# A change to a kernel

A Trainium2 kernel in raw Bass. Each change is traced through the code before it is run; then its result is given, and at the end why.

## The inputs

The reference program's inputs, by name, type and shape:

~~~text
L0_attn_inp: float32 [4, 2048, 512]
L0_attn_W_in: float32 [512, 2048]
L0_attn_conv_w: float32 [4, 1, 1024]
L0_attn_conv_b: float32 [1024]
L0_attn_W_x: float32 [1024, 32]
L0_attn_W_dt: float32 [1024, 1024]
L0_attn_b_dt: float32 [1024]
L0_attn_W_out: float32 [1024, 512]
L0_attn_A: float32 [1024, 16]
L0_attn_D: float32 [1024]
L0_ffn_W_r: float32 [512, 512]
L0_ffn_W_k: float32 [512, 512]
L0_ffn_W_v: float32 [512, 512]
L0_ffn_mu_r: float32 [512]
L0_ffn_mu_k: float32 [512]
~~~

## The kernel

This version passes the check below. Parts that the changes do not touch are left out, as marked.

~~~python
from contextlib import ExitStack
import concourse.bass as bass
from concourse import mybir
F32 = mybir.dt.float32
F32R = mybir.dt.float32r
ALU = mybir.AluOpType
ACT = mybir.ActivationFunctionType
P = 128
BATCH, SEQ, DM = 4, 2048, 512
DI, DS, KC = 1024, 16, 4
EPS = 1e-5
NB = DM // P
ND = DI // P
PAD_L, PAD_R = 1, 2
FT = 512
FJ = FT // P
FC = SEQ // FT
NX = FC
T = 256
TJ = T // P
TH = T + PAD_L + PAD_R
MC = SEQ // T
SG = 4
SD = 2
NG = DS // SG
NU = NG * ND
NC = 4
NH = 8
NM = 4
NL = 4
NA = 3
NP = 3
ROW = SEQ + PAD_L + PAD_R
def ffn_phase(nc, name, x_in, w_r, w_k, w_v, mu_r, mu_k, out, ahead, hT_pad=None):
# ... lines 35 to 37 left out
    with ExitStack() as ctx:
        def sb(n, shape, dt=F32):
            return ctx.enter_context(nc.sbuf_tensor(f"{name}_{n}", shape, dt))
        def sem(n):
            return ctx.enter_context(nc.semaphore(f"{name}_{n}"))
        ident = sb("ident", [P, P])
# ... lines 44 to 75 left out
        ps_kr = [ctx.enter_context(nc.psum_tensor(f"{name}_ps_kr{n}", [P, 512], F32)) for n in range(2)]
        ps_v = [ctx.enter_context(nc.psum_tensor(f"{name}_ps_v{n}", [P, 512], F32)) for n in range(FJ)]
        ps_t = [ctx.enter_context(nc.psum_tensor(f"{name}_ps_t{n}", [P, 512], F32)) for n in range(2)]
# ... lines 79 to 125 left out
        W_ORDER = (1, 0, 2)
        def groups(nth, of=range(NB)):
            return [(NB * nth + o, W_ORDER[nth], o) for o in of]
        def over_chunks(eng, prologue, body):
            if prologue:
                prologue()
            with eng.Fori(0, BATCH - 1) as b:
                for c in range(FC):
                    body(b, c, FC * b + c, 0)
            for c in range(FC):
                body(BATCH - 1, c, FC * (BATCH - 1) + c, FC - c)
        def norms_before_2(i, left):
            return 2 * i + 3 - {1: 2, 2: 1}.get(left, 0)
# ... lines 139 to 199 left out
            def power(which, k):
                pool.wait_ge(s_ve, k + 1)
                nc.gpsimd.tensor_tensor(rstd[:, which], ve[:, which], half[:, :], ALU.pow).then_inc(s_rs, 1)
            def shift(i, slot):
                pool.wait_ge(s_tc, NB * (i + 1))
                pool.wait_ge(s_prev, i + 1)
                pool.wait_ge(s_xr, i)
                nc.gpsimd.tensor_tensor(dsh[:, :, :], xhT[:, slot, :, 1:FT + 1], xhT[:, slot, :, 0:FT],
                                        ALU.subtract).then_inc(s_dsh, 1)
            def first_shift():
                pool.wait_ge(s_prev, 1)
                for f in range(NB):
                    pool.wait_ge(s_tc, f + 1)
                    nc.gpsimd.tensor_tensor(dsh[:, f, :], xhT[:, 0, f, 1:FT + 1], xhT[:, 0, f, 0:FT],
                                            ALU.subtract).then_inc(s_dsh0, 1)
            def prologue():
                power(0, 0)
                first_shift()
                power(0, 1)
                shift(1, 1)
                power(0, 2)
            def body(b, c, i, left):
                if left == 0 or left > 2:
                    shift(i + 2, c % 2)
                if mixer:
                    power(1, norms_before_2(i, left))
                if left == 0 or left > 3:
                    power(0, norms_before_2(i, left) + 1 if mixer else i + 3)
            over_chunks(pool, prologue, body)
        @block.scalar
        def _(act):
            def copy_weights(nth, of=range(NB)):
                for g, n, o in groups(nth, of):
                    act.wait_ge(s_wt, g + 1)
                    nc.scalar.activation(w_hi[:, n, o, :], ps_t[o % 2][:, :], ACT.Copy).then_inc(s_wh, 1)
            def first_high_xk():
                for f in range(NB):
                    act.wait_ge(s_mk, f + 1)
                    nc.scalar.activation(xk_hi[:, f, :], mix[:, f, :], ACT.Copy).then_inc(s_hi0, 1)
            def copy_xhT(i, slot, seq_start):
                if not (isinstance(i, int) and i < 2):
                    act.wait_ge(s_xr, i - 1)
                if seq_start:
                    nc.scalar.activation(xhT[:, slot, :, 0], ident[:, 0:NB], ACT.Copy, scale=0.0).then_inc(s_prev, 1)
                else:
                    act.wait_ge(s_tc, NB * i)
                    nc.scalar.activation(xhT[:, slot, :, 0], xhT[:, 1 - slot, :, FT], ACT.Copy).then_inc(s_prev, 1)
                for f in range(NB):
                    act.wait_ge(s_t, NB * i + f + 1)
                    nc.scalar.activation(xhT[:, slot, f, 1:FT + 1], ps_t[f % 2][:, :], ACT.Copy).then_inc(s_tc, 1)
            def high_xk(i):
                if not (isinstance(i, int) and i == 0):
                    act.wait_ge(s_kr, 2 * NB * i - NB)
                act.wait_ge(s_mk, NB * (i + 1))
                nc.scalar.activation(xk_hi[:, :, :], mix[:, :, :], ACT.Copy).then_inc(s_hi, 1)
            def high_xr(i):
                if not (isinstance(i, int) and i == 0):
                    act.wait_ge(s_kr, 2 * NB * i)
                act.wait_ge(s_mr, NB * (i + 1))
                nc.scalar.activation(xr_hi[:, :, :], mix[:, :, :], ACT.Copy).then_inc(s_hi, 1)
            def copy_k(i, tiles=range(NB)):
                for d in tiles:
                    act.wait_ge(s_kr, 2 * NB * i + d + 1)
                    nc.scalar.activation(ka[:, d, :], ps_kr[d % 2][:, :], ACT.Relu).then_inc(s_kre, 1)
                    act.wait_ge(s_kre, 2 * NB * i + d + 1)
                    nc.scalar.activation(ka[:, d, :], ka[:, d, :], ACT.Square).then_inc(s_sq, 1)
                    act.wait_ge(s_sq, NB * i + d + 1)
                    nc.scalar.activation(ka_hi[:, d, :], ka[:, d, :], ACT.Copy).then_inc(s_relu, 1)
            def copy_r(i, tiles):
                if not (isinstance(i, int) and i == 0):
                    act.wait_ge(s_x1, FJ * i)
                for j in tiles:
                    act.wait_ge(s_kr, 2 * NB * i + NB + j + 1)
                    nc.scalar.activation(rt[:, j, :], ps_kr[j % 2][:, :], ACT.Tanh, scale=0.5).then_inc(s_kre, 1)
            def second_norm(i, c):
                act.wait_ge(s_nb, i + 1)
                for j in range(FJ):
                    nc.scalar.activation(h2[:, j, :], x[c][:, j, :], ACT.Identity, bias=shift2[:, j:j + 1],
                                         scale=rstd[:, 1, j:j + 1]).then_inc(s_h2, 1)
            def add_second_norm(i, c):
                for j in range(FJ):
                    ins = nc.scalar.activation(x[c][:, j, :], x[c][:, j, :], ACT.Identity, bias=shift2[:, j:j + 1],
                                               scale=gain2[:, j:j + 1])
                ins.then_inc(s_xs, 1)
            def copy_h2T(i, blocks):
                for f in blocks:
                    act.wait_ge(s_t2, NB * i + f + 1)
                    nc.scalar.activation(h2T[:, f, 0:FT], ps_t[f % 2][:, :], ACT.Copy).then_inc(s_t2c, 1)
            def prologue():
                act.wait_ge(s_id, 3)
                copy_weights(0)
                copy_xhT(0, 0, True)
                first_high_xk()
                copy_weights(1, range(2))
                high_xr(0)
                copy_k(0, range(2))
                copy_weights(1, range(2, NB))
                copy_k(0, range(2, NB))
                copy_weights(2)
                copy_xhT(1, 1, False)
                high_xk(1)
                copy_r(0, range(FJ))
                high_xr(1)
# ... lines 303 to 328 left out
        def _(dve):
            V = nc.vector
            def moments(src, j):
                V.bn_stats(out=stats[:, j, :], in_=src[:, j, :]).then_inc(s_st, 1)
            def statistics(which, k):
                st = 2 * FJ * k
                dve.wait_ge(s_st, st + FJ)
                V.memset(mark[:, :], 0.0)
                for j in range(FJ):
                    V.bn_aggr(out=mv[:, which, j, :], in_=stats[:, j, :]).then_inc(s_st, 1)
                dve.wait_ge(s_st, st + 2 * FJ)
                V.tensor_scalar(ve[:, which], mv[:, which, :, 1], EPS, None, ALU.add).then_inc(s_ve, 1)
                dve.wait_ge(s_rs, k + 1)
            def norm(which, src, dst, k, done, before):
                for j in range(FJ):
                    moments(src, j)
                statistics(which, k)
                before()
                for j in range(FJ):
                    V.tensor_scalar(dst[:, j, :], src[:, j, :], mv[:, which, j, 0:1], rstd[:, which, j:j + 1],
                                    ALU.subtract, ALU.mult).then_inc(done, 1)
            def norm1(i, slot, k, nth):
                dve.wait_ge(s_x[slot], 16 * nth)
                def free():
                    if not (isinstance(i, int) and i == 0):
                        dve.wait_ge(s_t, NB * i)
                norm(0, x[slot], hx, k, s_hx, free)
            def mixed(i, slot, n, lo, hi, done, low):
# ... lines 357 to 364 left out
                for f in range(NB):
                    V.scalar_tensor_tensor(out=mix[:, f, :], in0=dsh[:, f, :], scalar=mu[:, n, f:f + 1],
                                           in1=xhT[:, slot, f, 0:FT], op0=ALU.mult, op1=ALU.add).then_inc(done, 1)
                dve.wait_ge(s_hi, 2 * i + 1 - n)
                V.tensor_tensor(lo[:, :, :], mix[:, :, :], hi[:, :, :].bitcast(F32), ALU.subtract).then_inc(low, 1)
            def mixed_k(i, slot):
                mixed(i, slot, 1, xk_lo, xk_hi, s_mk, s_xk)
            def mixed_r(i, slot):
                mixed(i, slot, 0, xr_lo, xr_hi, s_mr, s_xr)
            def split_k(i):
                for d in range(NB):
                    dve.wait_ge(s_relu, NB * i + d + 1)
                    V.tensor_tensor(ka_lo[:, d, :], ka[:, d, :], ka_hi[:, d, :].bitcast(F32),
                                    ALU.subtract).then_inc(s_ka, 1)
            def centre(half):
                for c in range(2 * half, 2 * half + 2):
                    dve.wait_ge(s_mean, c + 1)
                    for f in range(NB):
                        w = ahead.w_in[:, f, 512 * c:512 * (c + 1)]
                        ins = V.tensor_tensor(w, w, ps_kr[c % 2][:, :], ALU.subtract)
                    ins.then_inc(s_cen, 1)
            def split_weights(nth, of=range(NB)):
                for g, n, o in groups(nth, of):
                    dve.wait_ge(s_wh, g + 1)
                    V.tensor_tensor(w_lo[:, n, o, :], ps_t[o % 2][:, :], w_hi[:, n, o, :].bitcast(F32),
                                    ALU.subtract).then_inc(s_wc, 1)
            def first_mixed_k():
                dve.wait_ge(s_mu, 2 * 16)
                for f in range(NB):
                    dve.wait_ge(s_dsh0, f + 1)
                    V.scalar_tensor_tensor(out=mix[:, f, :], in0=dsh[:, f, :], scalar=mu[:, 1, f:f + 1],
                                           in1=xhT[:, 0, f, 0:FT], op0=ALU.mult, op1=ALU.add).then_inc(s_mk, 1)
                for f in range(NB):
                    dve.wait_ge(s_hi0, f + 1)
                    ins = V.tensor_tensor(xk_lo[:, f, :], mix[:, f, :], xk_hi[:, f, :].bitcast(F32), ALU.subtract)
                ins.then_inc(s_xk, 1)
# ... lines 401 to 412 left out
            def body(b, c, i, left):
                if mixer and left == 1:
                    centre(0)
                for j in range(FJ):
                    dve.wait_ge(s_v, FJ * i + j + 1)
                    dve.wait_ge(s_kre, 2 * NB * i + NB + j + 1)
                    V.scalar_tensor_tensor(out=rt[:, j, :], in0=rt[:, j, :], scalar=1.0, in1=ps_v[j][:, :],
                                           op0=ALU.add, op1=ALU.mult).then_inc(s_vt, 1)
                    dve.wait_ge(s_vt, FJ * i + j + 1)
                    V.scalar_tensor_tensor(out=x[c][:, j, :], in0=rt[:, j, :], scalar=0.25, in1=x[c][:, j, :],
                                           op0=ALU.mult, op1=ALU.add).then_inc(s_x1, 1)
                    if mixer:
                        dve.wait_ge(s_x1, FJ * i + j + 1)
                        moments(x[c], j)
                if mixer:
# ... lines 428 to 430 left out
                    V.scalar_tensor_tensor(out=shift2[:, :], in0=mv[:, 1, :, 0], scalar=-1.0, in1=rstd[:, 1],
                                           op0=ALU.mult, op1=ALU.mult)
                    V.tensor_scalar(gain2[:, :], rstd[:, 1], 1.0, None, ALU.add).then_inc(s_nb, 1)
                if mixer and left == 1:
                    centre(1)
# ... lines 436 to 446 left out
        def _(pe):
            M = nc.tensor
            def turn_weights(nth, of=range(NB)):
                for g, n, c in groups(nth, of):
                    if c == 0:
                        pe.wait_ge(s_w[n], 16)
                    if c >= 2 or nth == 2:
                        pe.wait_ge(s_wc, g - 1)
                    elif nth == 1:
                        pe.wait_ge(s_tc, NB - 1 + c)
                    for o in range(NB):
                        ins = M.transpose(ps_t[c % 2][:, o * P:(o + 1) * P],
                                          w_nat[n][:, o, c * P:(c + 1) * P], ident[:, :])
                    ins.then_inc(s_wt, 1)
            def turn(i, src, ready, done, copied_before, blocks=range(NB)):
                pe.wait_ge(ready, FJ * (i + 1))
                for f in blocks:
                    copied_before(f)
                    for j in range(FJ):
                        ins = M.transpose(ps_t[f % 2][:, j * P:(j + 1) * P], src[:, j, f * P:(f + 1) * P], ident[:, :])
                    ins.then_inc(done, 1)
            def turn1(i):
                def bank(f):
                    if f >= 2:
                        pe.wait_ge(s_tc, NB * i + f - 1)
                    elif isinstance(i, int) and i < 2:
                        pe.wait_ge(s_wc, (2 * i + 1) * NB - 1 + f)
                    elif mixer and not (isinstance(i, int) and i < 3):
                        pe.wait_ge(s_t2c, NB * (i - 2))
                    else:
                        pe.wait_ge(s_tc, NB * i)
                turn(i, hx, s_hx, s_t, bank)
            def turn2(i, blocks=range(NB)):
                def bank(f):
                    if f >= 2:
                        pe.wait_ge(s_t2c, NB * i + f - 1)
                    elif isinstance(i, int) and i >= BATCH * FC - 2:
                        pe.wait_ge(s_tc, NB * BATCH * FC)
                        if i == BATCH * FC - 1:
                            pe.wait_ge(s_t2c, NB * i)
                    else:
                        pe.wait_ge(s_tc, NB * (i + 3))
                turn(i, h2, s_h2, s_t2, bank, blocks)
            def bank_free(n, first):
                if not (first and n < 2):
                    pe.wait_ge(s_kre, n - 1)
            def split_product(ps, terms):
                last = len(terms) - 1
                for n, (a_hi, a_lo, b_hi, b_lo) in enumerate(terms):
                    M.matmul(ps, a_hi, b_lo, start=(n == 0), stop=False)
                    M.matmul(ps, a_hi, b_hi, start=False, stop=False)
                    ins = M.matmul(ps, a_lo, b_hi, start=False, stop=(n == last))
                return ins
            def k_products(i, tiles=range(NB)):
                pe.wait_ge(s_xk, i + 1)
                for d in tiles:
                    bank_free(2 * NB * i + d, isinstance(i, int) and i == 0 and d < 2)
                    o = slice(d * P, (d + 1) * P)
                    ins = split_product(ps_kr[d % 2][:, :], [
                        (w_hi[:, 1, f, o], w_lo[:, 1, f, o], xk_hi[:, f, :], xk_lo[:, f, :]) for f in range(NB)])
                    ins.then_inc(s_kr, 1)
            def r_products(i, tiles=range(FJ)):
                pe.wait_ge(s_xr, i + 1)
                for j in tiles:
                    bank_free(2 * NB * i + NB + j, False)
                    t = slice(j * P, (j + 1) * P)
                    ins = split_product(ps_kr[j % 2][:, :], [
                        (xr_hi[:, f, t], xr_lo[:, f, t], w_hi[:, 0, f, :], w_lo[:, 0, f, :]) for f in range(NB)])
                    ins.then_inc(s_kr, 1)
            def v_products(i, c):
                pe.wait_ge(s_ka, NB * (i + 1))
                if c == 0:
                    pe.wait_ge(s_xk, i + 2)
                else:
                    pe.wait_ge(s_vt, FJ * i)
                for j in range(FJ):
                    t = slice(j * P, (j + 1) * P)
                    ins = split_product(ps_v[j][:, :], [
                        (ka_hi[:, d, t], ka_lo[:, d, t], w_hi[:, 2, d, :], w_lo[:, 2, d, :]) for d in range(NB)])
                    ins.then_inc(s_v, 1)
            def prologue():
                pe.wait_ge(s_id, 3)
                turn_weights(0)
                turn1(0)
                turn_weights(1, range(2))
                k_products(0, range(2))
                turn_weights(1, range(2, NB))
                k_products(0, range(2, NB))
                turn_weights(2)
                turn1(1)
                r_products(0)
            def w_in_means(half):
                for c in range(2 * half, 2 * half + 2):
                    if half:
                        pe.wait_ge(s_cen, c - 1)
                    for f in range(NB):
                        ins = M.matmul(ps_kr[c % 2][:, :], mean_w[:, :], ahead.w_in[:, f, 512 * c:512 * (c + 1)],
                                       start=(f == 0), stop=(f == NB - 1))
                    ins.then_inc(s_mean, 1)
# ... lines 546 to 566 left out
def bcast(ap, n):
    return ap.unsqueeze(1).to_broadcast([ap.shape[0], n, ap.shape[1]])
def mixer_phase(nc, hT_pad, xs_in, ahead, w_dt, w_out, w_k, mu_r, mu_k, bc_dram, out):
    xs_v = xs_in.rearrange("b (c j p) d -> (b c) p j d", c=MC, p=P)
    out_v = out.rearrange("b (c j p) d -> (b c) p j d", c=MC, p=P)
    LAST = BATCH * MC - 1
    with ExitStack() as ctx:
        def sb(n, shape):
            return ctx.enter_context(nc.sbuf_tensor(f"mx_{n}", shape, F32))
        def sem(n):
            return ctx.enter_context(nc.semaphore(f"mx_{n}"))
        ident = sb("ident", [P, P])
# ... lines 579 to 581 left out
        cw, cb, bdt, d_sb, a_sb = ahead.cw, ahead.cb, ahead.bdt, ahead.d, ahead.a
# ... lines 583 to 593 left out
        hc = sb("hc", [P, NC, SD, T])
        hp = sb("hp", [P, NH, SG - SD, T])
        xo = sb("xo", [P, TJ, DM])
        ps_y = [ctx.enter_context(nc.psum_tensor(f"mx_ps_y{n}", [P, 512], F32)) for n in range(2)]
        ps_da = [ctx.enter_context(nc.psum_tensor(f"mx_ps_da{n}", [P, SD, T], F32)) for n in range(NA)]
        ps_m = [ctx.enter_context(nc.psum_tensor(f"mx_ps_m{n}", [P, 512], F32)) for n in range(NP)]
# ... lines 600 to 612 left out
        s_u = sem("u_ready")
# ... lines 614 to 622 left out
        s_du = sem("du_ready")
        s_m1 = sem("dbu_ready")
        s_da = sem("da_ready")
        s_sc = sem("scanned")
        s_kd = sem("psum_state_kept")
        s_st = sem("sbuf_state_kept")
        s_m2 = sem("psum_states_times_c")
        s_pr = sem("sbuf_states_times_c")
        s_rc = sem("psum_states_summed")
        s_r = sem("sbuf_states_summed")
        s_zc = sem("z_copied")
        s_zs = sem("z_silu")
        s_yd = sem("yd_ready")
        s_ya = sem("last_state_added")
        s_g = sem("gated")
        s_x = sem("xs_loaded")
        s_o = sem("out_ready")
        s_out = ahead.s_x2
        s_rst = sem("state_zeroed")
        block = ctx.enter_context(nc.Block())
        IN_AT = [NG * b - NU - 9 for b in range(ND)]
        GATE_AT = [NG * b - 11 for b in range(ND)]
        BC_AT = [-10]
        DT_AT = [NG * b - 8 for b in range(ND)]
        U_SILU_AT = [2 * NG * k - NU - 3 for k in range(ND // 2)]
        Z_SILU_AT = [2 * NG * k - 3 for k in range(ND // 2)]
        YG_AT = [NG * b + NG + 5 for b in range(ND)]
        OUT_AT = [NU + 2, NU + 3, NU + 6, NU + 7, NU + 11, NU + 14, NU + 15, NU + 18]
        OUT_PARTS = len(OUT_AT) // TJ
        LAST_OUT_AT = [24, 26]
        EVAC_AT = [NU + 9, NU + 20]
        TAPS, ZCOPY, COPY = 1, 1, 2
        RELU, EXP, LOG, ADD = 2, 2, 3, 4
        KEEP_LAG, SUMC_LAG, SUM_LAG = 1, 3, 4
        TIMES = list(range(0, NU - NG, 2)) + list(range(NU - NG, NU))
        TIMES_AT = [n + 4 if n < NU - NG else n + 3 for n in TIMES]
        EARLIEST = IN_AT[0]
        DA_BANK = [p % NA for p in range(2 * NU - 1)] + [1]
        def is0(i):
            return isinstance(i, int) and i == 0
        def due(units, n, i, lag=0):
            shifts = [s for s in (2, 1, 0, -1) if not isinstance(i, int) or 0 <= i + s <= LAST]
            return [(b, s) for s in shifts for b, at in enumerate(units) if at + lag == n - NU * s]
        def due_before(units, n, lag=0):
            return [(b, c) for c in (1, 0) for b, at in enumerate(units) if at + lag + NU * c == n]
        def due_after(units, n, lag=0):
            return [b for b, at in enumerate(units) if at + lag == NU + n]
        def m_bank(b):
            return ps_m[b % 2]
        def in_bank(b):
            return ps_m[(b + 1) % 2]
        ps_c = ps_m[2]
        def over_chunks(eng, prologue, body, sequence=None, epilogue=None):
            if prologue:
                prologue()
            if sequence:
                sequence(0)
# ... lines 680 to 693 left out
        def _(sp):
            def load_hT(b, c, par):
                sp.dma_start(hT[par][:, :, :], hT_pad[:, :, bass.ds(ROW * b + T * c, TH)]).then_inc(s_ht[par], 16)
            def spread(g, dst, done, first):
                rows = bc_dram[first + SG * g:first + SG * (g + 1), :].rearrange("s t -> (s t)")
                sp.dma_start(dst[:, g].rearrange("p s t -> p (s t)"),
                             rows.unsqueeze(0).to_broadcast([P, SG * T])).then_inc(done[g], 16)
            def store_bc(i):
                sp.wait_ge(s_bc, 16 * (i + 1))
                sp.dma_start(bc_dram[:, :], bc[:, :]).then_inc(s_bcd, 16)
            def store_out(i):
                sp.wait_ge(s_o, TJ * (i + 1))
                sp.dma_start(out_v[i], xo[:, :, :]).then_inc(s_out, 16)
# ... lines 707 to 736 left out
            def last_pair(b):
                for par in range(2):
                    chunk(MC * b + MC - 2 + par, par, b + 1, par)
# ... lines 740 to 750 left out
            for c in range(MC - 1):
                chunk(MC * (BATCH - 1) + c, c % 2, BATCH - 1, c + 2)
            sp.wait_ge(s_pz, ND * (LAST + 1))
            sp.dma_start(ahead.tokens(0), out.rearrange("b (c j p) d -> (b c) p j d", c=FC, p=P)[0]).then_inc(ahead.s_x0, 16)
            sp.dma_start(ahead.tokens(1), w_k.rearrange("(o p) c -> p o c", p=P)).then_inc(ahead.s_wk, 16)
            for n, m in enumerate((mu_r, mu_k)):
                sp.dma_start(ahead.mu[:, n, :], m.rearrange("(o p) -> p o", p=P),
                             allow_slow_non_contiguous=True).then_inc(ahead.s_mu, 16)
            store_out(LAST - 1)
            sp.wait_ge(s_out, 16 * LAST)
            sp.dma_start(xo[:, :, :], xs_v[LAST]).then_inc(s_x, 16)
            store_out(LAST)
        @block.gpsimd
        def _(pool):
            G = nc.gpsimd
            G.memset(ident[:, :], 0.0).then_inc(s_id, 1)
            pool.wait_ge(s_id, 1)
            G.affine_select(out=ident[:, :], in_=ident[:, :], compare_op=ALU.not_equal, fill=1.0,
                            base=0, pattern=[[-1, P]], channel_multiplier=1).then_inc(s_id, 1)
            def add_log(c, b):
                d = dl[:, b % NL, :]
                pool.wait_ge(s_sp, ND * c + (b + 1))
                G.tensor_tensor(d, d, en[:, b % 2, :], ALU.add).then_inc(s_dl, 1)
            def times_c(c, n):
                b, g = divmod(n, NG)
                k = 1 if b == ND - 1 else 2
                if b == 0:
                    for m in range(k):
                        pool.wait_ge(s_cl[g + m], 16 * (c + 1))
                h = hp[:, n % NH:n % NH + k, :, :]
                pool.wait_ge(s_st, NU * c + (n + k))
                G.tensor_tensor(h, h, cs[:, g:g + k, SD:SG, :], ALU.mult).then_inc(s_pr, k)
            def prologue():
                for n in range(EARLIEST, 0):
                    for b, c in due_before(DT_AT, n, ADD):
                        add_log(c, b)
            def body(i, par):
                for n in range(NU):
                    b, g = divmod(n, NG)
                    if g == 0:
                        pool.wait_ge(s_dl, ND * i + b + 1)
                        G.tensor_tensor(du[:, b % 2, :], dl[:, b % NL, :], u[:, par, b, :], ALU.mult).then_inc(s_du, 1)
                    if b == 0:
                        pool.wait_ge(s_bl[g], 16 * (i + 1))
                    if g == 0:
                        pool.wait_ge(s_du, ND * i + b + 1)
                    if not (is0(i) and n < NM):
                        pool.wait_ge(s_sc, 2 * NU * i + 2 * (n - NM + 1))
                    G.tensor_tensor(dbu[:, n % NM], bs[:, g], bcast(du[:, b % 2, :], SG), ALU.mult).then_inc(s_m1, 1)
                    for m, s in due(TIMES_AT, n, i):
                        times_c(i + s, TIMES[m])
                    for bb, s in due(DT_AT, n, i, ADD):
                        add_log(i + s, bb)
            def epilogue():
                for n in range(NU):
                    for m in due_after(TIMES_AT, n):
                        times_c(LAST, TIMES[m])
            over_chunks(pool, prologue, body, None, epilogue)
        @block.scalar
        def _(act):
            A = nc.scalar
            def first_tap(c, cp, b):
                act.wait_ge(s_pi, ND * c + (b + 1))
                if not (isinstance(c, int) and c < 2):
                    act.wait_ge(s_yd, ND * (c - 2) + (b + 1))
                A.activation(u[:, cp, b, :], in_bank(b)[:, 0:T], ACT.Identity, bias=cb[:, b:b + 1],
                             scale=cw[:, 0, b:b + 1]).then_inc(s_c0, 1)
            def silu_u(c, cp, k):
                q = u[:, cp, 2 * k:2 * k + 2, :]
                act.wait_ge(s_cq, ND * c + (2 * k + 2))
                A.activation(q, q, ACT.Silu).then_inc(s_u, 2)
            def copy_z(c, cp, b):
                act.wait_ge(s_pz, ND * c + (b + 1))
                if b == 0 and not (isinstance(c, int) and c < 2):
                    act.wait_ge(s_po, TJ * (c - 1))
                A.activation(gy[:, cp, b, :], m_bank(b)[:, 0:T], ACT.Copy).then_inc(s_zc, 1)
            def silu_z(c, cp, k):
                q = gy[:, cp, 2 * k:2 * k + 2, :]
                act.wait_ge(s_zc, ND * c + (2 * k + 2))
                A.activation(q, q, ACT.Silu).then_inc(s_zs, 2)
            def copy_bc(c):
                act.wait_ge(s_pb, c + 1)
                if not is0(c):
                    act.wait_ge(s_bcd, 16 * c)
                A.activation(bc[:, :], ps_c[0:2 * DS, 0:T], ACT.Copy).then_inc(s_bc, 16)
            def relu(c, b):
                act.wait_ge(s_pd, ND * c + (b + 1))
                if not (is0(c) and b < 2):
                    act.wait_ge(s_dl, ND * c + (b - 1))
                A.activation(en[:, b % 2, :], m_bank(b)[:, 0:T], ACT.Abs, bias=bdt[:, b:b + 1]).then_inc(s_abs, 1)
                A.activation(dl[:, b % NL, :], m_bank(b)[:, 0:T], ACT.Relu, bias=bdt[:, b:b + 1]).then_inc(s_rl, 1)
            def exp_neg(c, b):
                act.wait_ge(s_abs, ND * c + (b + 1))
                A.activation(en[:, b % 2, :], en[:, b % 2, :], ACT.Exp, scale=-1.0).then_inc(s_en, 1)
            def log(c, b):
                act.wait_ge(s_en, ND * c + (b + 1))
                A.activation(en[:, b % 2, :], en[:, b % 2, :], ACT.Ln, bias=1.0).then_inc(s_sp, 1)
            def keep(c, n):
                b, g = divmod(n, NG)
                act.wait_ge(s_sc, 2 * (NU * c + n + 1))
                A.activation(hst[:, b, SG * g + SD:SG * (g + 1)], hp[:, n % NH, :, T - 1], ACT.Copy).then_inc(s_st, 1)
            def before(p):
                return max(q for q in range(p - 2 * NU, p) if DA_BANK[q % (2 * NU)] == DA_BANK[p])
            def bank_scanned(i, p):
                if not is0(i) or before(p) >= 0:
                    act.wait_ge(s_sc, 2 * NU * i + (before(p) + 1))
            def keep_psum(i, p):
                m = before(p) // 2
                if is0(i) and m < 0:
                    return
                b, g = divmod(m % NU, NG)
                act.wait_ge(s_m2, NU * i + (m + 1))
                A.activation(hst[:, b, SG * g:SG * g + SD], ps_da[DA_BANK[p]][:, :, T - 1], ACT.Copy).then_inc(s_kd, 1)
            def psum_kept(i, p):
                m = before(p) // 2
                if not is0(i) or m >= 0:
                    act.wait_ge(s_kd, NU * i + (m + 1))
            def prologue():
                act.wait_ge(s_wv, 16 * 6)
                A.preload_act_table_set("silu_and_others")
                for n in range(EARLIEST, 0):
                    for b, c in due_before(IN_AT, n, TAPS):
                        first_tap(c, c, b)
                    if n == DT_AT[0] + RELU:
                        A.preload_act_table_set("natural_log_exp_and_others")
                    for b, c in due_before(DT_AT, n, RELU):
                        relu(c, b)
                    for b, c in due_before(GATE_AT, n, ZCOPY):
                        copy_z(c, c, b)
                    for b, c in due_before(BC_AT, n, COPY):
                        copy_bc(c)
                    for b, c in due_before(DT_AT, n, EXP):
                        exp_neg(c, b)
                    for b, c in due_before(DT_AT, n, LOG):
                        log(c, b)
                    if due_before(Z_SILU_AT, n):
                        A.preload_act_table_set("silu_and_others")
                    for k, c in due_before(U_SILU_AT, n):
                        silu_u(c, c, k)
                    for k, c in due_before(Z_SILU_AT, n):
                        silu_z(c, c, k)
                    if due_before(Z_SILU_AT, n):
                        A.preload_act_table_set("natural_log_exp_and_others")
            def body(i, par):
                for n in range(NU):
# ... lines 896 to 906 left out
                        for k in range(SD):
                            s = SG * g + SD * half + k
                            ins = A.activation(ps_da[DA_BANK[p]][:, k, :], dl[:, b % NL, :], ACT.Exp, scale=a_sb[:, b, s:s + 1])
                        ins.then_inc(s_da, 1)
                        if half == 0:
                            for bb, s in due(DT_AT, n, i, RELU):
                                relu(i + s, bb)
                            for bb, s in due(IN_AT, n, i, TAPS):
                                first_tap(i + s, (par + s) % 2, bb)
                    if n >= KEEP_LAG:
                        keep(i, n - KEEP_LAG)
                    elif not is0(i):
                        keep(i - 1, NU + n - KEEP_LAG)
                    for bb, s in due(GATE_AT, n, i, ZCOPY):
                        copy_z(i + s, (par + s) % 2, bb)
                    for bb, s in due(BC_AT, n, i, COPY):
                        copy_bc(i + s)
                    for bb, s in due(DT_AT, n, i, EXP):
                        exp_neg(i + s, bb)
                    for bb, s in due(DT_AT, n, i, LOG):
                        log(i + s, bb)
                    if due(Z_SILU_AT, n, i):
                        A.preload_act_table_set("silu_and_others")
                        for k, s in due(Z_SILU_AT, n, i):
                            silu_z(i + s, (par + s) % 2, k)
                        for k, s in due(U_SILU_AT, n, i):
                            silu_u(i + s, (par + s) % 2, k)
                        A.preload_act_table_set("natural_log_exp_and_others")
            def epilogue():
                for n in range(NU):
                    if n < KEEP_LAG:
                        keep(LAST, NU + n - KEEP_LAG)
            over_chunks(act, prologue, body, None, epilogue)
        @block.vector
        def _(dve):
            V = nc.vector
            def weights():
                dve.wait_ge(s_wv, 16 * 6)
            def conv(c, cp, b, step):
                q = u[:, cp, b, :]
                if step == 1:
                    dve.wait_ge(s_c0, ND * c + (b + 1))
                else:
                    dve.wait_ge(s_cv, (KC - 2) * ND * c + ((KC - 2) * b + step - 1))
                V.scalar_tensor_tensor(out=q, in0=in_bank(b)[:, step:step + T], scalar=cw[:, step, b:b + 1],
                                       in1=q, op0=ALU.mult, op1=ALU.add).then_inc(s_cq if step == KC - 1 else s_cv, 1)
            def with_skip(c, cp, b):
                dve.wait_ge(s_r, NU * c + NG * (b + 1))
                V.scalar_tensor_tensor(out=ps_y[b % 2][:, 0:T], in0=u[:, cp, b, :], scalar=d_sb[:, b:b + 1],
                                       in1=ps_y[b % 2][:, 0:T], op0=ALU.mult, op1=ALU.add).then_inc(s_yd, 1)
            def add_last_state(c, b):
                y = ps_y[b % 2][:, 0:T]
                dve.wait_ge(s_yd, ND * c + (b + 1))
                V.tensor_tensor(y, y, hp[:, (NG * (b + 1) - 1) % NH, SG - SD - 1, :], ALU.add).then_inc(s_ya, 1)
            def gated(c, cp, b):
                q = gy[:, cp, b, :]
                dve.wait_ge(s_zs, ND * c + (b + 1))
                dve.wait_ge(s_ya, ND * c + (b + 1))
                V.tensor_tensor(q, ps_y[b % 2][:, 0:T], q, ALU.mult).then_inc(s_g, 1)
            def residual(c, j):
                dve.wait_ge(s_po, TJ * c + (j + 1))
                dve.wait_ge(s_x, 16 * (c + 1))
                ps = ps_m[j] if isinstance(c, int) and c == LAST else ps_c
                V.tensor_tensor(xo[:, j, :], ps[:, :], xo[:, j, :], ALU.add).then_inc(s_o, 1)
            def scan(i, n, half, k):
                b, g = divmod(n, NG)
                p = 2 * n + half
                if k == 0:
                    dve.wait_ge(s_da, 2 * NU * i + (p + 1))
                s = SD * half + k
                da = ps_da[DA_BANK[p]][:, k, :]
                ins = V.tensor_tensor_scan(da if half == 0 else hp[:, n % NH, k, :], da, dbu[:, n % NM, s, :],
                                           hst[:, b, SG * g + s:SG * g + s + 1], ALU.mult, ALU.add)
                if k == SD - 1:
                    ins.then_inc(s_sc, 1)
            def times_c(i, n):
                b, g = divmod(n, NG)
                dve.wait_ge(s_sc, 2 * NU * i + (2 * n + 1))
                if b == 0:
                    dve.wait_ge(s_cl[g], 16 * (i + 1))
                if not (is0(i) and n < NC):
                    dve.wait_ge(s_rc, NU * i + (n - NC + 1))
                V.tensor_tensor(hc[:, n % NC, :, :], ps_da[DA_BANK[2 * n]][:, :, :], cs[:, g, 0:SD, :],
                                ALU.mult).then_inc(s_m2, 1)
            def prologue():
                weights()
                for n in range(EARLIEST, 0):
                    for b, c in due_before(IN_AT, n, TAPS):
                        for step in range(1, KC):
                            conv(c, c, b, step)
            seq = {}
            def sequence(b):
                if not is0(b):
                    dve.wait_ge(s_st, NU * MC * b)
                    dve.wait_ge(s_kd, NU * MC * b)
                V.memset(hst[:, :, :], 0.0).then_inc(s_rst, 1)
                seq["now"] = b
            def finish(i, par, n):
                for b, s in due(YG_AT, n, i):
                    add_last_state(i + s, b)
                for j, s in due(EVAC_AT, n, i):
                    residual(i + s, j)
                for b, s in due(YG_AT, n, i):
                    gated(i + s, (par + s) % 2, b)
            def taps(i, par, n, step):
                for b, s in due(IN_AT, n, i, TAPS):
                    conv(i + s, (par + s) % 2, b, step)
            def body(i, par):
                for n in range(NU):
# ... lines 1016 to 1021 left out
                        if n == NU - 2:
                            dve.wait_ge(s_kd, NU * i)
                    dve.wait_ge(s_m1, NU * i + (n + 1))
                    if not (is0(i) and n < NH):
                        dve.wait_ge(s_r, NU * i + (n - NH + 1))
                    scan(i, n, 0, 0)
                    scan(i, n, 0, 1)
                    scan(i, n, 1, 0)
                    times_c(i, n)
                    for b, s in due(YG_AT, n, i):
                        with_skip(i + s, (par + s) % 2, b)
                    scan(i, n, 1, 1)
                    taps(i, par, n, 1)
                    taps(i, par, n, 2)
                    finish(i, par, n)
                    taps(i, par, n, 3)
            def epilogue():
                for n in range(NU):
                    for b in due_after(YG_AT, n):
                        with_skip(LAST, LAST % 2, b)
                        add_last_state(LAST, b)
                        gated(LAST, LAST % 2, b)
                for j in range(TJ):
                    residual(LAST, j)
            over_chunks(dve, prologue, body, sequence, epilogue)
        @block.tensor
        def _(pe):
            M = nc.tensor
            def input_product(c, cp, b):
                if is0(c):
                    if b >= 2:
                        pe.wait_ge(s_cq, b - 1)
                elif not (isinstance(c, int) and c == 1 and b == 0):
                    pe.wait_ge(s_rl, ND * (c - 1) + b)
                if b == 0:
                    pe.wait_ge(s_ht[cp], 8 * (c - cp) + 16)
                for f in range(NB):
                    ins = M.matmul(in_bank(b)[:, 0:TH], w_in_sb[:, f, b * P:(b + 1) * P], hT[cp][:, f, :],
                                   start=(f == 0), stop=(f == NB - 1))
                ins.then_inc(s_pi, 1)
            def gate_product(c, cp, b):
                if isinstance(c, int) and c == LAST and b > 0:
                    pe.wait_ge(s_rl, ND * c + b - 1)
                else:
                    pe.wait_ge(s_cq, ND * (c + 1) + b)
                for f in range(NB):
                    ins = M.matmul(m_bank(b)[:, 0:T], w_in_sb[:, f, DI + b * P:DI + (b + 1) * P], hT[cp][:, f, PAD_L:PAD_L + T],
                                   start=(f == 0), stop=(f == NB - 1))
                ins.then_inc(s_pz, 1)
            def bc_product(c, cp):
                if not (isinstance(c, int) and c < 2):
                    pe.wait_ge(s_o, TJ * (c - 1))
                pe.wait_ge(s_u, ND * (c + 1))
                for k in range(ND):
                    ins = M.matmul(ps_c[0:2 * DS, 0:T], w_x_sb[:, k, :], u[:, cp, k, :],
                                   start=(k == 0), stop=(k == ND - 1))
                ins.then_inc(s_pb, 1)
            def dt_product(c, cp, b):
                pe.wait_ge(s_zc, ND * c + (b + 1))
                pe.wait_ge(s_u, ND * (c + 1))
                for k in range(ND):
                    ins = M.matmul(m_bank(b)[:, 0:T], w_dt_sb[:, k, b * P:(b + 1) * P], u[:, cp, k, :],
                                   start=(k == 0), stop=(k == ND - 1))
                ins.then_inc(s_pd, 1)
            def out_product(c, cp, j, bs):
                if bs[0] == 0 and j == 0:
                    pe.wait_ge(s_bc, 16 * (c + 2))
                elif bs[0] == 0:
                    pe.wait_ge(s_o, TJ * c + j)
                pe.wait_ge(s_g, ND * c + (bs[-1] + 1))
                for b in bs:
                    ins = M.matmul(ps_c[:, :], gy[:, cp, b, j * P:(j + 1) * P], w_out_sb[:, b, :],
                                   start=(b == 0), stop=(b == ND - 1), skip_group_check=True)
                if bs[-1] == ND - 1:
                    ins.then_inc(s_po, 1)
            def last_out_product(j, bs):
                if bs[0] == 0:
                    pe.wait_ge(s_rl, ND * (LAST + 1))
                pe.wait_ge(s_g, ND * LAST + (bs[-1] + 1))
                for b in bs:
                    ins = M.matmul(ps_m[j][:, :], gy[:, LAST % 2, b, j * P:(j + 1) * P], w_out_sb[:, b, :],
                                   start=(b == 0), stop=(b == ND - 1), skip_group_check=True)
                if bs[-1] == ND - 1:
                    ins.then_inc(s_po, 1)
            def sum_psum_states(c, n):
                b, g = divmod(n, NG)
                if g == 0 and (b >= 2 or not is0(c)):
                    pe.wait_ge(s_g, ND * c + (b - 1))
                pe.wait_ge(s_m2, NU * c + (n + 1))
                for k in range(SD):
                    ins = M.matmul(ps_y[b % 2][:, 0:T], ident[:, :], hc[:, n % NC, k, :],
                                   start=(g == 0 and k == 0), stop=False, skip_group_check=True)
                ins.then_inc(s_rc, 1)
            def sum_states(c, n):
                b, g = divmod(n, NG)
                pe.wait_ge(s_pr, NU * c + (n + 1))
                last = 1 if g == NG - 1 else 0
                for k in range(SG - SD - last):
                    ins = M.matmul(ps_y[b % 2][:, 0:T], ident[:, :], hp[:, n % NH, k, :],
                                   start=False, stop=(g == NG - 1), skip_group_check=True)
                ins.then_inc(s_r, 1)
            def prologue():
                for n in range(EARLIEST, 0):
                    for b, c in due_before(DT_AT, n):
                        pe.wait_ge(s_wdt, 16)
                        dt_product(c, c, b)
                    for b, c in due_before(GATE_AT, n):
                        gate_product(c, c, b)
                    for b, c in due_before(IN_AT, n):
                        input_product(c, c, b)
                    for b, c in due_before(BC_AT, n):
                        pe.wait_ge(s_wv, 16 * 6)
                        bc_product(c, c)
                pe.wait_ge(s_id, 2)
                pe.wait_ge(s_wo, 16)
# ... lines 1137 to 1161 left out
            def epilogue():
                for n in range(SUM_LAG):
                    if n == 2:
                        for j in range(TJ):
                            last_out_product(j, range(4, 6))
                    if n == 3:
                        for j in range(TJ):
                            last_out_product(j, range(6, 7))
                    sum_states(LAST, NU + n - SUM_LAG)
                    if n < SUMC_LAG:
                        sum_psum_states(LAST, NU + n - SUMC_LAG)
                for j in range(TJ):
                    last_out_product(j, range(7, 8))
            over_chunks(pe, prologue, body, None, epilogue)
class Ahead:
    def __init__(self, nc, ctx, w_in, conv_w, conv_b, w_x, b_dt, d_vec, a_mat):
        def sb(n, shape):
            return ctx.enter_context(nc.sbuf_tensor(f"mx_{n}", shape, F32))
        def sem(n):
            return ctx.enter_context(nc.semaphore(f"mx_{n}"))
# ... lines 1182 to 1207 left out
    def tokens(self, n):
        return self.w_in[:, n, :].rearrange("p (j d) -> p j d", j=FJ)
    def channels(self, n):
        return self.w_in[:, n, :].rearrange("p (f t) -> p f t", f=NB)
def program(nc, inp, w_in, conv_w, conv_b, w_x, w_dt, b_dt, w_out, a_mat, d_vec, w_r, w_k, w_v, mu_r, mu_k, out):
    xs = nc.dram_tensor("xs_scratch", (BATCH, SEQ, DM), F32).ap()
    x2 = nc.dram_tensor("x2_scratch", (BATCH, SEQ, DM), F32).ap()
    hT_pad = nc.dram_tensor("hT_scratch", (P, NB, BATCH * ROW), F32).ap()
    bc_dram = nc.dram_tensor("bc_scratch", (2 * DS, T), F32).ap()
    with ExitStack() as ctx:
        ahead = Ahead(nc, ctx, w_in, conv_w, conv_b, w_x, b_dt, d_vec, a_mat)
        ffn_phase(nc, "f1", inp, w_r, w_k, w_v, mu_r, mu_k, xs, ahead, hT_pad)
        mixer_phase(nc, hT_pad, xs, ahead, w_dt, w_out, w_k, mu_r, mu_k, bc_dram, x2)
        ffn_phase(nc, "f2", x2, w_r, w_k, w_v, mu_r, mu_k, out, ahead)
_INS = ["L0_attn_inp", "L0_attn_W_in", "L0_attn_conv_w", "L0_attn_conv_b", "L0_attn_W_x", "L0_attn_W_dt",
        "L0_attn_b_dt", "L0_attn_W_out", "L0_attn_A", "L0_attn_D", "L0_ffn_W_r", "L0_ffn_W_k", "L0_ffn_W_v",
        "L0_ffn_mu_r", "L0_ffn_mu_k"]
def kernel(**inputs):
# ... lines 1226 to 1230 left out
    for name in _INS:
        a = np.ascontiguousarray(inputs[name])
        arrays[f"in_{name}"] = a
        args.append(nc.dram_tensor(f"in_{name}", a.shape, mybir.dt.from_np(a.dtype), kind="ExternalInput").ap())
    args.append(nc.dram_tensor("out_dram", (BATCH, SEQ, DM), F32, kind="ExternalOutput").ap())
# ... lines 1236 to 1239 left out
~~~

## The check

Each version is built for the chip and then run in the instruction-level simulator with its race detector on. The run must end, and the outputs must be finite and agree with the reference within bounds. A version can fail by a data race, a semaphore race, a deadlock, NaN or inf, wrong values, a read of memory that it has not written, or a refusal by the build. The simulator fills memory that was never written with NaN and refuses most reads of bytes that still belong to an earlier tile.

## Change 1, to the kernel above

~~~diff
--- before.py
+++ after.py
@@ -632,8 +632,8 @@
         s_r = sem("sbuf_states_summed")
         s_zc = sem("z_copied")
         s_zs = sem("z_silu")
-        s_yd = sem("yd_ready")
-        s_ya = sem("last_state_added")
+        s_yd = sem("skip_in_psum")
+        s_ya = sem("last_states_added")
         s_g = sem("gated")
         s_x = sem("xs_loaded")
         s_o = sem("out_ready")
@@ -646,6 +646,7 @@
         DT_AT = [NG * b - 8 for b in range(ND)]
         U_SILU_AT = [2 * NG * k - NU - 3 for k in range(ND // 2)]
         Z_SILU_AT = [2 * NG * k - 3 for k in range(ND // 2)]
+        SKIP_AT = [NG * b - 1 for b in range(ND)]
         YG_AT = [NG * b + NG + 5 for b in range(ND)]
         OUT_AT = [NU + 2, NU + 3, NU + 6, NU + 7, NU + 11, NU + 14, NU + 15, NU + 18]
         OUT_PARTS = len(OUT_AT) // TJ
@@ -667,6 +668,8 @@
             return [(b, c) for c in (1, 0) for b, at in enumerate(units) if at + lag + NU * c == n]
         def due_after(units, n, lag=0):
             return [b for b, at in enumerate(units) if at + lag == NU + n]
+        def y_sum(b):
+            return ps_y[b % 2][:, T * (b // 2 % 2):T * (b // 2 % 2 + 1)]
         def m_bank(b):
             return ps_m[b % 2]
         def in_bank(b):
@@ -812,13 +815,18 @@
             def first_tap(c, cp, b):
                 act.wait_ge(s_pi, ND * c + (b + 1))
                 if not (isinstance(c, int) and c < 2):
-                    act.wait_ge(s_yd, ND * (c - 2) + (b + 1))
+                    act.wait_ge(s_du, ND * (c - 2) + (b + 1))
                 A.activation(u[:, cp, b, :], in_bank(b)[:, 0:T], ACT.Identity, bias=cb[:, b:b + 1],
                              scale=cw[:, 0, b:b + 1]).then_inc(s_c0, 1)
             def silu_u(c, cp, k):
                 q = u[:, cp, 2 * k:2 * k + 2, :]
                 act.wait_ge(s_cq, ND * c + (2 * k + 2))
                 A.activation(q, q, ACT.Silu).then_inc(s_u, 2)
+            def skip(c, cp, b):
+                act.wait_ge(s_u, ND * c + 2 * (b // 2) + 2)
+                if not (is0(c) and b < 4):
+                    act.wait_ge(s_g, ND * c + (b - 3))
+                A.activation(y_sum(b), u[:, cp, b, :], ACT.Copy, scale=d_sb[:, b:b + 1]).then_inc(s_yd, 1)
             def copy_z(c, cp, b):
                 act.wait_ge(s_pz, ND * c + (b + 1))
                 if b == 0 and not (isinstance(c, int) and c < 2):
@@ -883,6 +891,8 @@
                         exp_neg(c, b)
                     for b, c in due_before(DT_AT, n, LOG):
                         log(c, b)
+                    for b, c in due_before(SKIP_AT, n):
+                        skip(c, c, b)
                     if due_before(Z_SILU_AT, n):
                         A.preload_act_table_set("silu_and_others")
                     for k, c in due_before(U_SILU_AT, n):
@@ -925,6 +935,8 @@
                         exp_neg(i + s, bb)
                     for bb, s in due(DT_AT, n, i, LOG):
                         log(i + s, bb)
+                    for bb, s in due(SKIP_AT, n, i):
+                        skip(i + s, (par + s) % 2, bb)
                     if due(Z_SILU_AT, n, i):
                         A.preload_act_table_set("silu_and_others")
                         for k, s in due(Z_SILU_AT, n, i):
@@ -950,19 +962,16 @@
                     dve.wait_ge(s_cv, (KC - 2) * ND * c + ((KC - 2) * b + step - 1))
                 V.scalar_tensor_tensor(out=q, in0=in_bank(b)[:, step:step + T], scalar=cw[:, step, b:b + 1],
                                        in1=q, op0=ALU.mult, op1=ALU.add).then_inc(s_cq if step == KC - 1 else s_cv, 1)
-            def with_skip(c, cp, b):
+            def add_last_states(c, b):
+                y = y_sum(b)
                 dve.wait_ge(s_r, NU * c + NG * (b + 1))
-                V.scalar_tensor_tensor(out=ps_y[b % 2][:, 0:T], in0=u[:, cp, b, :], scalar=d_sb[:, b:b + 1],
-                                       in1=ps_y[b % 2][:, 0:T], op0=ALU.mult, op1=ALU.add).then_inc(s_yd, 1)
-            def add_last_state(c, b):
-                y = ps_y[b % 2][:, 0:T]
-                dve.wait_ge(s_yd, ND * c + (b + 1))
-                V.tensor_tensor(y, y, hp[:, (NG * (b + 1) - 1) % NH, SG - SD - 1, :], ALU.add).then_inc(s_ya, 1)
+                for n in (NG * b + NG - 2, NG * b + NG - 1):
+                    V.tensor_tensor(y, y, hp[:, n % NH, SG - SD - 1, :], ALU.add).then_inc(s_ya, 1)
+                    dve.wait_ge(s_ya, 2 * (ND * c + b) + n % 2 + 1)
             def gated(c, cp, b):
                 q = gy[:, cp, b, :]
                 dve.wait_ge(s_zs, ND * c + (b + 1))
-                dve.wait_ge(s_ya, ND * c + (b + 1))
-                V.tensor_tensor(q, ps_y[b % 2][:, 0:T], q, ALU.mult).then_inc(s_g, 1)
+                V.tensor_tensor(q, y_sum(b), q, ALU.mult).then_inc(s_g, 1)
             def residual(c, j):
                 dve.wait_ge(s_po, TJ * c + (j + 1))
                 dve.wait_ge(s_x, 16 * (c + 1))
@@ -1003,7 +1012,7 @@
                 seq["now"] = b
             def finish(i, par, n):
                 for b, s in due(YG_AT, n, i):
-                    add_last_state(i + s, b)
+                    add_last_states(i + s, b)
                 for j, s in due(EVAC_AT, n, i):
                     residual(i + s, j)
                 for b, s in due(YG_AT, n, i):
@@ -1028,8 +1037,6 @@
                     scan(i, n, 0, 1)
                     scan(i, n, 1, 0)
                     times_c(i, n)
-                    for b, s in due(YG_AT, n, i):
-                        with_skip(i + s, (par + s) % 2, b)
                     scan(i, n, 1, 1)
                     taps(i, par, n, 1)
                     taps(i, par, n, 2)
@@ -1038,8 +1045,7 @@
             def epilogue():
                 for n in range(NU):
                     for b in due_after(YG_AT, n):
-                        with_skip(LAST, LAST % 2, b)
-                        add_last_state(LAST, b)
+                        add_last_states(LAST, b)
                         gated(LAST, LAST % 2, b)
                 for j in range(TJ):
                     residual(LAST, j)
@@ -1105,19 +1111,19 @@
                     ins.then_inc(s_po, 1)
             def sum_psum_states(c, n):
                 b, g = divmod(n, NG)
-                if g == 0 and (b >= 2 or not is0(c)):
-                    pe.wait_ge(s_g, ND * c + (b - 1))
+                if g == 0:
+                    pe.wait_ge(s_yd, ND * c + (b + 1))
                 pe.wait_ge(s_m2, NU * c + (n + 1))
                 for k in range(SD):
-                    ins = M.matmul(ps_y[b % 2][:, 0:T], ident[:, :], hc[:, n % NC, k, :],
-                                   start=(g == 0 and k == 0), stop=False, skip_group_check=True)
+                    ins = M.matmul(y_sum(b), ident[:, :], hc[:, n % NC, k, :],
+                                   start=False, stop=False, skip_group_check=True)
                 ins.then_inc(s_rc, 1)
             def sum_states(c, n):
                 b, g = divmod(n, NG)
                 pe.wait_ge(s_pr, NU * c + (n + 1))
-                last = 1 if g == NG - 1 else 0
+                last = 1 if g >= NG - 2 else 0
                 for k in range(SG - SD - last):
-                    ins = M.matmul(ps_y[b % 2][:, 0:T], ident[:, :], hp[:, n % NH, k, :],
+                    ins = M.matmul(y_sum(b), ident[:, :], hp[:, n % NH, k, :],
                                    start=False, stop=(g == NG - 1), skip_group_check=True)
                 ins.then_inc(s_r, 1)
             def prologue():
~~~

### Trace

**1. The diff in order.**
- `s_yd`, `s_ya`: renamed, same objects. `SKIP_AT = [NG*b - 1]` is added.
- `y_sum(b)`: bank `ps_y[b % 2]`, columns 0:256 or 256:512 by `b // 2 % 2`.
- `first_tap`: the wait on `s_yd` becomes one on `s_du`.
- `skip` (ScalarE): writes `y_sum(b)`, increments `s_yd`; called from prologue and body.
- `with_skip` is removed. `add_last_states` adds two `hp` states, two `s_ya` increments per block.
- `gated` reads `y_sum(b)` and loses its `s_ya` wait.
- `sum_psum_states`: waits on `s_yd` instead of `s_g`, `start=False` throughout.
- `sum_states`: `last = 1` for the last two units of a block.

**2. Constants.** NG = 4, ND = 8, NU = 32. SKIP_AT = -1, 3, 7, ..., 27. YG_AT = 9, 13, ..., 37. `y_sum`: b=0 is bank 0 low, b=1 bank 1 low, b=2 bank 0 high, b=3 bank 1 high, b=4 bank 0 low again. ND is a multiple of 4, so the rotation continues over chunks. Blocks b and b-4 share bytes; blocks b and b-2 share a bank.

**3. `u` reuse in `first_tap`.** Is `u[:, cp, b]` of chunk c-2 still being read? Its readers are Pool's `du`, ScalarE's `skip`, and the PE products. `s_du >= 8(c-2)+b+1` covers Pool. `skip(c-2, b)` stands at 4b-1 and `first_tap(c, b)` at 4b+24 counted from c-2, on the same queue; what orders them is that PE waits for `s_yd` of that `skip` in `sum_psum_states` before it issues `input_product(c, b)`, whose `s_pi` `first_tap` waits for. For the PE, the last `dt_product(c-2, 7)` reads every `u` slice; `input_product(c, b)` waits `s_rl >= 8(c-1)+b` for a looped chunk, so all relus of c-2 are done, hence their products. `s_pi` carries this to `first_tap`. Closed.

**4. Operands of `skip`.** `d_sb` was read by DVE after `s_wv` 96, and ScalarE's prologue waits for the same value. `u` is covered by `s_u >= 8c + 2(b//2) + 2`: b=0 gives 2, b=7 gives 8. ScalarE may write fp32 to PSUM and take a `[P,1]` scale. `Copy` with a pointer scale is not seen elsewhere in the printed code; the activation-table notes describe pointer scales generally. No refusal is shown.

**5. Accumulation onto a ScalarE seed.** No matmul on `ps_y` now has `start=True`. Does the first product overwrite the seed? By the Trainium skill's PSUM page, ScalarE writes leave the `has_written` bits alone, and a matmul without `first_mm` adds only where a bit is set. The bits come from the previous matmuls in those physical banks. `ps_y` is the first of eight banks here (2+3+3); in the first `ffn_phase` `ps_kr` is the first of eight (2+4+2). With the same order of allocation, `ps_y` falls on `ps_kr`. Each `ps_kr` group starts with `start=True` and writes all 128 partitions and 512 columns, so every bit ends set. The seed is then added to. This rests on the allocation order, but nothing printed contradicts it.

**6. `add_last_states` and the counts.** `s_r >= 32c + 4(b+1)` means both `sum_states` of units 4b+2 and 4b+3 are done, and they waited on `s_pr`, so Pool's product is in `hp`. The PE now takes only k=0 for those two units, and DVE adds k=1 of each: nothing missing or doubled. Slot (4b+2)%8 is rewritten by unit 4b+10's scan; `finish` runs at 4b+9, ahead of it on DVE. `s_ya` targets are 2(8c+b)+1 and +2, matching two increments. `gated` follows the second wait. Closed.

**7. Deadlock.** `skip(b)` at ScalarE unit 4b-1 needs `gated(b-4)` from DVE unit 4b-7. PE's `s_yd` wait at unit 4b+3 needs that `skip`. DVE at 4b+9 needs PE's unit 4b+7. All point backwards; no cycle.

**8. Same bytes.** `skip(b)` against `gated(b-4)`: `act.wait_ge(s_g, ND*c + (b-3))` closes it. PE against `skip`: `s_yd` closes it.

**9. Same bank, other half.** The PSUM page of the Trainium skill says any two of these engines in one bank and quadrant collide even at disjoint columns, and that guarding must be by bank. Is `skip(0, 2)`, writing bank 0 columns 256:512, ordered after block 0's products into bank 0 columns 0:256?

Its own waits: `s_u >= 4`; the `s_g` wait is skipped because `is0(c) and b < 4`. It stands at ScalarE unit 7. Block 0's last products by the lags are `sum_psum_states(3)` in PE slot 6, `sum_states(2)` in slot 6 and `sum_states(3)` in slot 7 (PE's body is left out; SUM_LAG = 4 and SUMC_LAG = 3 give the slots).

Indirect orders into ScalarE unit 7:
- `keep(0, 6)` waits `s_sc >= 14`. DVE has then passed `times_c(6)`, which waited `s_rc >= 3`: only psum sums 0, 1, 2. No `s_r` wait occurs before unit 8.
- PE products: the latest ones consumed are `gate_product` at slot 5 (`copy_z` at unit 6), `dt_product` at slot 4, `input_product` at slot 3; the next are at slots 7 and 8, consumed at unit 8 and later.
- Pool's `s_dl` adds no later product of the PE.

So `sum_states(3)` and `skip(0, 2)` have no order, and both fall around unit 7: PE writes bank 0 while ScalarE writes bank 0, all 128 partitions.

**10. Steady state and the other pair.** For general b, `skip(b)` waits only for block b-4, while block b-2's `sum_states(4b-5)` stands in PE slot 4b-1, the same slot. Also `sum_psum_states(4b)` waits `s_yd` and `s_m2 >= 4b+1`, given by DVE in unit 4b, but `add_last_states(b-2)` and `gated(b-2)` use that bank in DVE unit 4b+1. The removed line `pe.wait_ge(s_g, ND * c + (b - 1))` was exactly the order between them; its replacement does not reach `gated(b-2)`. DVE access against PE write is thus also unordered.

**11. Weighing.** Data flow, counts and bytes hold. The seed's written bits look set, which removes wrong values as the leading risk. What remains is the bank shared by blocks b and b-2 with three engines using it, first met at `skip(0, 2)` against `sum_states(3)` in bank 0, and recurring in every later block. The forecast is a PSUM bank conflict, reported as a data race; the residual doubt is whether the detector judges by bank or by bytes.

Verdict before the run: it fails with a data race (chance of passing: 23 in 100).

### Result

The version failed with a data race.

~~~text
PsumBankConflict: PSUM bank conflict (core 0): Activation WRITE(mx_ps_y0) and the earlier PE WRITE(mx_ps_y0) both use PSUM bank 0, partitions 0-31, and nothing orders them: the earlier instruction is PE instruction #3006 and engine Activation is only synchronized with PE instructions through #2998.
Prior Instruction I-37773 :  PE Matmult wait:S[mx_sbuf_states_times_c]>=4 out=[dt.float32@mx_ps_y0_set:[[512, 128], [1, 256]]] in=[dt.float32@mx_hp_set+1536:[[4096, 128], [1, 256]], dt.float32@mx_ident_set:[[128, 128], [1, 128]]] start_tensor_calc=False stop_tensor_calc=True tile_size=(128, 128) tile_position=(0, 0)  update:S[mx_sbuf_states_summed]++1
Current Instruction I-9350 : ACT Activation wait:S[mx_u_ready]>=4 out=[dt.float32@mx_ps_y0_set+256:[[512, 128], [1, 256]]] in=[dt.float32@mx_u_set+512:[[4096, 128], [1, 256]], 0, dt.float32@mx_d_set+2:[[8, 128], [1, 1]], 0] func=ActivationFunctionType.Copy  update:S[mx_skip_in_psum]++1
~~~

## Trying a fix

Steps 9 and 10 found this fault. PE #3006 is `sum_states(0, 3)`, the Activation is `skip(0, 2)` with `s_u >= 4`, and both use bank 0. `skip(b)` must follow `gated(b-2)`, hence `s_g` at b - 1, and stand after DVE unit 4b+1.

~~~diff
--- before.py
+++ after.py
@@ -647,5 +647,5 @@
         U_SILU_AT = [2 * NG * k - NU - 3 for k in range(ND // 2)]
         Z_SILU_AT = [2 * NG * k - 3 for k in range(ND // 2)]
-        SKIP_AT = [NG * b - 1 for b in range(ND)]
+        SKIP_AT = [NG * b + 2 for b in range(ND)]
         YG_AT = [NG * b + NG + 5 for b in range(ND)]
         OUT_AT = [NU + 2, NU + 3, NU + 6, NU + 7, NU + 11, NU + 14, NU + 15, NU + 18]
@@ -825,6 +825,6 @@
             def skip(c, cp, b):
                 act.wait_ge(s_u, ND * c + 2 * (b // 2) + 2)
-                if not (is0(c) and b < 4):
-                    act.wait_ge(s_g, ND * c + (b - 3))
+                if not (is0(c) and b < 2):
+                    act.wait_ge(s_g, ND * c + (b - 1))
                 A.activation(y_sum(b), u[:, cp, b, :], ACT.Copy, scale=d_sb[:, b:b + 1]).then_inc(s_yd, 1)
             def copy_z(c, cp, b):
~~~

`gated(b-2)` ends that bank's earlier use in DVE unit 4b+1; `skip(b)` in ScalarE unit 4b+2 waits for it, and `s_yd` holds PE slot 4b+3. All three engines are thus ordered per bank, and every wait points backwards. DVE unit 4b+4 is the first to need that slot's sum. Left are a deadlock through left-out PE lines and wrong values, should the written bits under the seed not be set. Chance of passing: 79 in 100.

The patched version passed the check.

The run confirms the order through `gated(b-2)` and bears out step 5's set written bits; nothing was run on a chip. The patch cures the fault but gives up the overlap of blocks b and b-2, so the upper halves gain nothing. "Stand after DVE unit 4b+1" is too strong: `skip` follows its unit's Exp activations, so ScalarE unit 4b+1 shows no cycle in the printed lines. The prologue's `skip` loop is now empty.

## Why change 1 failed

By the page that step 9 cites, two engines in one bank and quadrant collide even at disjoint columns, and a colliding ScalarE write is mostly dropped. The fault is therefore real on a chip whenever the two overlap in time; this was not run there.

Before the change ScalarE did not write `ps_y`, and each block's first product, except in the first two blocks of chunk 0, waited for `s_g` of block b-2. That protected the whole bank.

The trace in hindsight. Step 9 decided the case: it named both instructions of the message, and its count of `s_rc >= 3` holds. The message settles that the detector judges by bank, and that `ps_y0` is bank 0, part of step 5's reading of the allocation. The failing run left the seed's written bits untested; the patched version's pass agrees with step 5 on them.

Steps 7, 9 and 10 take PE slots from lags, as the PE body is left out. Step 10's second fault, the next PE block against `gated(b-2)`, was not reached in the failing run. The patched version does not have it: `skip` waits for `gated(b-2)`, and the PE waits for `skip` through `s_yd`. The new wait alone, at the old place, would close a cycle: ScalarE unit 4b-1 would wait for DVE unit 4b+1, which needs `s_da` from later ScalarE units, if each unit issues its own Exps, as the printed part of that loop suggests; its first lines are left out.

To carry over. When a change packs a second accumulator into the other half of a PSUM bank, check that every access to one half is ordered, in either direction, with every access that another engine makes to the other half in the same quadrant, because the guard has to be by bank and quadrant, not by bytes.
